# Self-attention and ternary-weight feed-forward layer with residual, two sequences

A Trainium2 kernel in raw Bass, and a series of changes to it. Each change is traced through the code, then its result is given.

The kernel normalises each 512-token group twice, transposes both results on the tensor engine, and computes the query, value and hidden projections group by group, with fp32 values split into bf16 parts. The scalar engine evacuates PSUM and applies Gelu, the vector engine forms the remainders of the splits and adds the value bias, and the pool engine builds the residual and stages the values. The attention phase then runs per head: one pass finds row maxima, a second feeds `Exp` on the scalar engine, and `pv_block` accumulates values and row sums. The last phase divides by the sums, projects, adds the residual and stores. Every engine has its own instruction list, and counting semaphores alone order their accesses to the shared SBUF tiles and PSUM banks.

## The inputs

The reference program's inputs, by name, type and shape:

~~~text
L0_attn_x: float32 [2, 2048, 256]
L0_attn_ln1_g: float32 [256]
L0_attn_ln1_b: float32 [256]
L0_attn_w_in: float32 [768, 256]
L0_attn_b_in: float32 [768]
L0_attn_w_out: float32 [256, 256]
L0_attn_b_out: float32 [256]
L0_ffn_W1: float32 [1024, 256]
L0_ffn_b1: float32 [1024]
L0_ffn_W2: float32 [256, 1024]
L0_ffn_b2: float32 [256]
~~~

## The kernel

This version passes the check below.

~~~python
from contextlib import ExitStack
import concourse.bass as bass
from concourse import mybir
F32 = mybir.dt.float32
BF16 = mybir.dt.bfloat16
ALU = mybir.AluOpType
ACT = mybir.ActivationFunctionType
AX = mybir.AxisListType
ds = bass.ds
P = 128
EPS = 1e-5
BANK = 512
KEY_PARTS = (0, 1, 2, 0, 1, 0)
QRY_PARTS = (0, 0, 0, 1, 1, 2)
AHEAD = 2
ROT = 3
def wait(eng, sem, value):
    if not isinstance(value, int) or value > 0:
        eng.wait_ge(sem, value)
def attention_ffn(nc, x, ln_g, ln_b, wq_t, wv_t, wo_t, bq, bv, bo, w1_t, b1, w2_t, b2, ident, out):
    NB, L, C = x.shape
    FF = w1_t.shape[1]
    D = 16
    H = C // D
    NH = NB * H
    KC = C // P
    KF = FF // P
    NBLK = L // P
    NCH = L // BANK
    TG = BANK // P
    NT = NB * L // P
    NG = NT // TG
    GB = NG // NB
    HC = P // D
    NHALF = 2 * NBLK
    NE = NBLK * NCH
    SPLIT = len(KEY_PARTS) * D
    KROWS = SPLIT + 2
    W = 2 * BANK
    SCALE = 1.0 / float(D) ** 0.5
    assert NCH == 4 and NB == 2 and NH > 2 * ROT
    x_v = x.rearrange("b (g t p) c -> (b g) p t c", t=TG, p=P)
    out_v = out.rearrange("b (g t p) c -> (b g) p t c", t=TG, p=P)
    q_dram = nc.dram_tensor("q_parts", (3, C, NB * L), BF16, kind="Internal").ap()
    o_dram = nc.dram_tensor("o_heads", (NH, NCH, 2 * D, BANK), F32, kind="Internal").ap()
    r_dram = nc.dram_tensor("o_recip", (NH, NCH, BANK), F32, kind="Internal").ap()
    ctx = ExitStack()
    with ctx:
        def sb(name, shape, dt=F32):
            return ctx.enter_context(nc.sbuf_tensor(name, shape, dt))
        def sem(name):
            return ctx.enter_context(nc.semaphore(name))
        wq = sb("wq", [P, KC, C]); wv = sb("wv", [P, KC, C]); wo = sb("wo", [P, KC, C])
        w1 = sb("w1", [P, KC * FF]); w2 = sb("w2", [P, KF * C])
        w1t = sb("w1_ternary", [P, KC, FF], BF16)
        w2t = sb("w2_ternary", [P, KF, C], BF16)
        idf = sb("ident_f32", [P, P]); idb = sb("ident_bf16", [P, P], BF16)
        ones = sb("ones", [P, P])
        g_col = sb("g_col", [P, KC]); b_col = sb("b_col", [P, KC])
        bq_col = sb("bq_col", [P, KC]); b1_col = sb("b1_col", [P, KF])
        bv_row = sb("bv_row", [P, C]); bo_row = sb("bo_row", [P, C]); b2_row = sb("b2_row", [P, C])
        bias_row = sb("bias_row", [P, C])
        wabs = sb("wabs", [P, 2]); thr = sb("thr", [P, 2]); half = sb("half", [P, 2]); nhalf = sb("nhalf", [P, 2])
        expo = sb("minus_half", [P, TG])
        xin = sb("xin", [P, TG, C]); xn = sb("xn", [P, TG, C]); zn = sb("zn", [P, TG, C])
        stats = sb("stats", [P, TG, 6]); mv = sb("mean_var", [P, TG, 2])
        carrier = sb("wait_carrier", [P, 1])
        eps = sb("eps", [P, TG])
        veps = sb("var_eps", [P, TG]); rstd = sb("rstd", [P, TG])
        x1 = sb("x1", [P, KC, BANK], BF16); x2 = sb("x2", [P, KC, BANK], BF16); x3 = sb("x3", [P, KC, BANK], BF16)
        xr = sb("x_rest", [P, KC, BANK])
        zt = sb("zt", [P, KC, BANK])
        qf = sb("qf", [P, KC, BANK]); qr = sb("q_rest", [P, KC, BANK])
        qp = sb("q_split", [P, KC, 3, BANK], BF16)
        hid = sb("hidden", [P, KF, BANK])
        hid3 = sb("hidden3", [P, KF, BANK], BF16)
        hp = [w1[:, :].bitcast(BF16).rearrange("p (f n) -> p f n", f=KF),
              w2[:, :].bitcast(BF16).rearrange("p (f n) -> p f n", f=KF), hid3]
        below = hid3[:, :, :].rearrange("p f n -> p (f n)").bitcast(F32)
        f2 = sb("ffn_out", [P, TG, C])
        resid = sb("resid", [P, NT, C])
        v_all = sb("v_all", [P, NT, C])
        key = [sb(f"key{i}", [P, L], BF16) for i in range(ROT)]
        qry = [sb(f"qry{i}", [P, L], BF16) for i in range(ROT)]
        vst = sb("v_ones", [P, NBLK, 2 * D])
        prob = [w1, w2]
        part_max = sb("part_max", [P, NBLK, 2]); neg_max = sb("neg_max", [P, NBLK])
        max_split = sb("max_split", [P, 2, NBLK], BF16)
        max_rows = sb("max_rows", [2 * NBLK, P], BF16)
        o_sb = xin[:, 0:2, :].rearrange("p t c -> p (t c)")
        sums, rsum = ([z[0:H * NCH, 2 * b:2 * b + 2, :].rearrange("p t c -> p (t c)") for b in range(NB)]
                      for z in (xn, zn))
        ot = [hid[:, KC * i:KC * (i + 1), :] for i in range(2)]
        rb = [hid[:, KC * (i + 2):KC * (i + 3), :] for i in range(2)]
        on = [xr, qf]
        y = [z[:, :, :].rearrange("p k (t c) -> p (k t) c", c=C) for z in (zt, qr)]
        ps = ctx.enter_context(nc.psum_tensor("ps", [P, 8 * BANK], F32))
        def bank(b, n=1):
            return ps[:, b * BANK:(b + n) * BANK]
        tr_x = [bank(0), bank(1)]
        tr_z = [bank(2), bank(3)]
        pq = [bank(4), bank(5)]
        pf = [bank(6), bank(7)]
        pa = [bank(0, 2), bank(2, 2)]
        pb = [bank(4), bank(5)]
        pb_last = [bank(4), bank(5), bank(0), bank(1)]
        pv = bank(6)
        pm = bank(7)[:, 0:P // 2].bitcast(BF16)
        py = [bank(0), bank(1)]
        s_id = sem("ident_loaded"); s_col = sem("columns_loaded"); s_row = sem("rows_loaded")
        s_wq = sem("wq_loaded"); s_wv = sem("wv_loaded"); s_wo = sem("wo_loaded")
        s_w = [sem("w1_loaded"), sem("w2_loaded")]
        s_c = sem("ones_done"); s_pc = sem("pool_constants"); s_x = sem("x_loaded"); s_idb = sem("ident_bf16_done")
        s_wa = sem("weight_abs_sums"); s_wp = sem("weight_scales"); s_wd = sem("weight_dve")
        s_ln = sem("ln_dve"); s_rs = sem("ln_pool"); s_xb = sem("x_plus_bias")
        s_tr = sem("transposed"); s_x1 = sem("x1"); s_xr = sem("x_rest_done"); s_x2 = sem("x2"); s_x3 = sem("x3")
        s_z = sem("zt_done"); s_q = sem("q_psum"); s_qa = sem("q_biased"); s_qr = sem("q_rest_done")
        s_q2 = sem("q2"); s_q3 = sem("q3"); s_qs = sem("q_stored"); s_v = sem("v_psum"); s_vd = sem("v_done")
        s_h = sem("hidden_psum"); s_g = sem("gelu_done"); s_hr = sem("hidden_rest"); s_h2 = sem("hidden2"); s_h3 = sem("hidden3_done");
        s_f = sem("ffn_psum"); s_fe = sem("ffn_evacuated")
        s_ra = sem("resid_done")
        s_ld = [sem(f"head_loaded{i}") for i in range(ROT)]; s_a = sem("pass_a"); s_r = sem("row_max"); s_m = sem("max_dve")
        s_mt = sem("max_transposed"); s_mc = sem("max_copied"); s_mr = sem("max_rows_in_place")
        s_b = sem("pass_b"); s_e = sem("exp_done"); s_vs = sem("v_staged"); s_pv = sem("pv_done")
        s_o = sem("o_evacuated"); s_os = sem("o_stored")
        s_sl = sem("sums_loaded"); s_rc = sem("recip_done"); s_rw = sem("recip_stored")
        s_ol = [sem(f"o_loaded{i}") for i in range(2)]; s_on = sem("o_normalised"); s_y = sem("y_psum"); s_yd = sem("y_done")
        s_out = [sem(f"out_stored{i}") for i in range(2)]
        def a_half(eng, h, v, a):
            n = a % 2
            wait(eng, s_r, NHALF * h + a - 1)
            blk, half_ = a // 2, a % 2
            for j in range(2):
                col = half_ * W + j * BANK
                mm = eng.matmul(pa[n][:, j * BANK:(j + 1) * BANK], key[v][0:SPLIT, blk * P:(blk + 1) * P],
                                qry[v][0:SPLIT, col:col + BANK], start=True, stop=True)
            mm.then_inc(s_a, 1)
        def max_transpose(eng, h):
            eng.wait_ge(s_m, 3 * h + 3)
            wait(eng, s_mc, h)
            eng.transpose(pm[0:2 * NBLK, 0:P], max_split[:, :, :].rearrange("p s k -> p (s k)"), idb[:, :]).then_inc(s_mt, 1)
        def pv_block(eng, h, kb):
            eng.wait_ge(s_e, NE * h + NCH * (kb + 1))
            if kb % (NBLK // 2) == 0:
                eng.wait_ge(s_vs, 2 * h + 1 + kb // (NBLK // 2))
            if kb == 0:
                wait(eng, s_o, h)
            for c in range(NCH):
                mm = eng.matmul(pv[32 * c:32 * c + 2 * D, :], vst[:, kb, :],
                                prob[kb % 2][:, c * BANK:(c + 1) * BANK],
                                start=(kb == 0), stop=(kb == NBLK - 1))
            mm.then_inc(s_pv, 1)
        def b_chunk(eng, h, v, kb, c, ring):
            i = NCH * kb + c
            if i == 0:
                eng.wait_ge(s_mr, 16 * (h + 1))
            if ring is pb or i < 2:
                wait(eng, s_e, NE * h + i - 1)
            elif i >= len(ring):
                wait(eng, s_e, NE * h + i + 1 - len(ring))
            eng.matmul(ring[i % len(ring)], key[v][0:KROWS, kb * P:(kb + 1) * P],
                       qry[v][0:KROWS, c * BANK:(c + 1) * BANK], start=True, stop=True).then_inc(s_b, 1)
        def pe_head(eng, j, k):
            h = j * ROT + k
            first, left = isinstance(h, int) and h == 0, NH - 1 - h if isinstance(h, int) else ROT
            ring = pb if left else pb_last
            if not left:
                eng.wait_ge(s_r, NHALF * NH)
            for kb in range(NBLK):
                b_chunk(eng, h, k % ROT, kb, 0, ring)
                b_chunk(eng, h, k % ROT, kb, 1, ring)
                if kb > 0:
                    pv_block(eng, h, kb - 1)
                elif not first:
                    pv_block(eng, h - 1, NBLK - 1)
                b_chunk(eng, h, k % ROT, kb, 2, ring)
                b_chunk(eng, h, k % ROT, kb, 3, ring)
                ahead = 1 + (kb + AHEAD) // NBLK
                if left >= ahead:
                    blk = (kb + AHEAD) % NBLK
                    if blk == 0:
                        eng.wait_ge(s_ld[(k + ahead) % ROT], 96 * (j + (k + ahead) // ROT + 1))
                    a_half(eng, h + ahead, (k + ahead) % ROT, 2 * blk)
                    a_half(eng, h + ahead, (k + ahead) % ROT, 2 * blk + 1)
                if kb == NBLK - AHEAD and left >= 1:
                    max_transpose(eng, h + 1)
            if left == 0:
                pv_block(eng, h, NBLK - 1)
        block = ctx.enter_context(nc.Block())
        @block.sync
        def _(sp):
            sp.dma_start(xin[:, :, :], x_v[0]).then_inc(s_x, 16)
            for dst, src, s in ((wq, wq_t, s_wq), (wv, wv_t, s_wv), (wo, wo_t, s_wo)):
                sp.dma_start(dst[:, :, :], src.rearrange("(k p) n -> p k n", p=P)).then_inc(s, 16)
            def store_q(g):
                sp.wait_ge(s_q3, KC * (g + 1))
                for k in range(KC):
                    sp.dma_start(q_dram[:, k * P:(k + 1) * P, ds(g * BANK, BANK)].rearrange("s p n -> p s n"),
                                 qp[:, k, :, :]).then_inc(s_qs, 16)
            with sp.Fori(1, NG) as g:
                sp.wait_ge(s_ln, 6 * g)
                sp.wait_ge(s_xb, g)
                sp.dma_start(xin[:, :, :], x_v[ds(g, 1)].rearrange("o p t c -> (o p) t c")).then_inc(s_x, 16)
                store_q(g - 1)
            def load_head(h, v):
                b, hh = h // H, h % H
                src = q_dram[:, ds(hh * D, D), ds(b * L, L)]
                sp.dma_start(key[v][0:3 * D, :], src).then_inc(s_ld[v], 16)
                sp.dma_start(key[v][3 * D:5 * D, :], src[0:2]).then_inc(s_ld[v], 16)
                sp.dma_start(key[v][5 * D:6 * D, :], src[0]).then_inc(s_ld[v], 16)
                at = 0
                for part, times in ((0, 3), (1, 2), (2, 1)):
                    one = src[part:part + 1].to_broadcast((times, D, L)) if times > 1 else src[part]
                    sp.dma_start(qry[v][at * D:(at + times) * D, :], one).then_inc(s_ld[v], 16)
                    at += times
            def max_rows_in(h, v):
                sp.wait_ge(s_mc, h + 1)
                sp.dma_start(qry[v][SPLIT:KROWS, :].rearrange("s (k p) -> s k p", p=P), max_rows[:, :]).then_inc(s_mr, 16)
            def store_o(h):
                sp.wait_ge(s_o, h + 1)
                sp.dma_start(o_dram[ds(h, 1)].rearrange("h c r n -> (h c r) n"), o_sb).then_inc(s_os, 16)
            load_head(0, 0)
            load_head(1, 1)
            store_q(NG - 1)
            sp.wait_ge(s_qs, 16 * KC * NG)
            max_rows_in(0, 0)
            load_head(2, 2)
            max_rows_in(1, 1)
            def sp_head(h, i):
                sp.wait_ge(s_b, NE * h)
                load_head(h + 2, (i + 2) % ROT)
                store_o(h - 1)
                max_rows_in(h + 1, (i + 1) % ROT)
            n_it = (NH - 3) // ROT
            with sp.Fori(0, n_it) as j:
                for u in range(ROT):
                    sp_head(j * ROT + (u + 1), u + 1)
            for h in range(1 + n_it * ROT, NH):
                if h + 2 < NH:
                    sp_head(h, h)
                else:
                    store_o(h - 1)
                    if h + 1 < NH:
                        max_rows_in(h + 1, (h + 1) % ROT)
            def spread_recip(b):
                sp.dma_start(sums[b], o_dram[b * H:(b + 1) * H, :, D, :].rearrange("h c n -> (h c) n")).then_inc(s_sl, 16)
                sp.wait_ge(s_rc, b + 1)
                sp.dma_start(r_dram[b * H:(b + 1) * H].rearrange("h c n -> (h c) n"), rsum[b]).then_inc(s_rw, 16)
                sp.wait_ge(s_rw, 16 * (b + 1))
            def load_o(b):
                for c in range(NCH):
                    g = b * NCH + c
                    wait(sp, s_on, KC * (g - 1))
                    for k in range(KC):
                        h0 = b * H + k * HC
                        sp.dma_start(ot[c % 2][:, k, :], o_dram[ds(h0, HC), c, 0:D, :]).then_inc(s_ol[c % 2], 16)
                        sp.dma_start(rb[c % 2][:, k, :],
                                     r_dram[ds(h0, HC), c:c + 1, :].to_broadcast((HC, D, BANK))).then_inc(s_ol[c % 2], 16)
            sp.wait_ge(s_os, 16 * (NH - 1))
            spread_recip(0)
            load_o(0)
            store_o(NH - 1)
            sp.wait_ge(s_os, 16 * NH)
            spread_recip(1)
            load_o(1)
            for i in range(2):
                sp.wait_ge(s_out[i], 16 * NG // 2)
        @block.gpsimd
        def _(pool):
            sets = [(expo[:, :], -0.5), (eps[:, :], EPS), (vst[:, :, :], 1.0)] + [(k[SPLIT:P, :], 1.0) for k in key]
            for n, (dst, value) in enumerate(sets):
                pool.memset(dst, value).then_inc(s_pc, 1)
                pool.wait_ge(s_pc, n + 1)
            pool.wait_ge(s_row, 48)
            pool.tensor_tensor(bias_row[:, :], bo_row[:, :], b2_row[:, :], ALU.add).then_inc(s_row, 1)
            pool.wait_ge(s_row, 49)
            def group(g, add=True):
                for n in range(2):
                    pool.wait_ge(s_ln, 6 * g + 3 * n + 2)
                    pool.tensor_tensor(veps[:, :], mv[:, :, 1], eps[:, :], ALU.add).then_inc(s_rs, 1)
                    pool.wait_ge(s_rs, 4 * g + 2 * n + 1)
                    pool.tensor_tensor(rstd[:, :], veps[:, :], expo[:, :], ALU.pow).then_inc(s_rs, 1)
                for t in range(TG):
                    last = pool.tensor_tensor(resid[:, ds(g * TG + t, 1), :].rearrange("p o c -> p (o c)"),
                                              xin[:, t, :], bias_row[:, :], ALU.add)
                last.then_inc(s_xb, 1)
                if add:
                    add_ffn(g - 2)
            def add_ffn(g):
                pool.wait_ge(s_fe, 2 * (g + 1))
                pool.wait_ge(s_xb, g + 1)
                pool.tensor_tensor(resid[:, ds(g * TG, TG), :], resid[:, ds(g * TG, TG), :], f2[:, :, :],
                                   ALU.add).then_inc(s_ra, 1)
            group(0, add=False)
            group(1, add=False)
            with pool.Fori(2, NG) as g:
                group(g)
            def stage(h, n):
                b, hh = h // H, h % H
                k0 = n * NBLK // 2
                pool.tensor_copy(vst[:, k0:k0 + NBLK // 2, 0:D],
                                 v_all[:, ds(b * NBLK + k0, NBLK // 2), ds(hh * D, D)]).then_inc(s_vs, 1)
            pool.wait_ge(s_vd, TG * NG)
            stage(0, 0)
            stage(0, 1)
            add_ffn(NG - 2)
            add_ffn(NG - 1)
            with pool.Fori(1, NH) as h:
                for n in range(2):
                    pool.wait_ge(s_pv, NBLK * h - NBLK // 2 * (1 - n))
                    stage(h, n)
        @block.vector
        def _(dve):
            dve.memset(ones[:, :], 1.0).then_inc(s_c, 1)
            def ternary(j, src, dst):
                n = 4 * j
                dve.wait_ge(s_wp, j + 1)
                dve.tensor_scalar(thr[:, j:j + 1], pf[j][:, 0:1], 1.0 / (FF * C), 1e-8,
                                  ALU.mult, ALU.max).then_inc(s_wd, 1)
                dve.wait_ge(s_wd, n + 1)
                dve.tensor_scalar(half[:, j:j + 1], thr[:, j:j + 1], 0.5, None, ALU.mult)
                dve.tensor_scalar(nhalf[:, j:j + 1], thr[:, j:j + 1], -0.5, None, ALU.mult).then_inc(s_wd, 1)
                dve.wait_ge(s_wd, n + 2)
                dve.tensor_scalar(below, src[:, :], nhalf[:, j:j + 1], None, ALU.is_lt).then_inc(s_wd, 1)
                dve.wait_ge(s_wd, n + 3)
                dve.scalar_tensor_tensor(out=dst[:, :, :].rearrange("p k n -> p (k n)"), in0=src[:, :],
                                         scalar=half[:, j:j + 1], in1=below, op0=ALU.is_gt,
                                         op1=ALU.subtract).then_inc(s_wd, 1)
            def norm(g, n, src, dst):
                base = 6 * g + 3 * n
                for t in range(TG):
                    last = dve.bn_stats(stats[:, t, :], src[:, t, :])
                last.then_inc(s_ln, 1)
                dve.wait_ge(s_ln, base + 1)
                dve.memset(carrier[:, :], 0.0)
                for t in range(TG):
                    last = dve.bn_aggr(mv[:, t, :], stats[:, t, :])
                last.then_inc(s_ln, 1)
                dve.wait_ge(s_ln, base + 2)
                dve.wait_ge(s_rs, 4 * g + 2 * n + 2)
                for t in range(TG):
                    last = dve.tensor_scalar(dst[:, t, :], src[:, t, :], mv[:, t, 0:1], rstd[:, t:t + 1],
                                             ALU.subtract, ALU.mult)
                last.then_inc(s_ln, 1)
                dve.wait_ge(s_ln, base + 3)
            def norms(g):
                dve.wait_ge(s_x, 16 * (g + 1))
                wait(dve, s_tr, g)
                norm(g, 0, xin, xn)
                norm(g, 1, xn, zn)
            def operands(g):
                dve.wait_ge(s_tr, g + 1)
                wait(dve, s_x2, KC * g)
                for k in range(KC):
                    dve.wait_ge(s_x1, KC * g + k + 1)
                    dve.tensor_tensor(xr[:, k, :], tr_x[k], x1[:, k, :], ALU.subtract).then_inc(s_xr, 1)
                wait(dve, s_v, 2 * g)
                for k in range(KC):
                    dve.tensor_scalar(zt[:, k, :], tr_z[k], g_col[:, k:k + 1], b_col[:, k:k + 1],
                                      ALU.mult, ALU.add).then_inc(s_z, 1)
                for k in range(KC):
                    dve.wait_ge(s_x2, KC * g + k + 1)
                    dve.tensor_tensor(x3[:, k, :], xr[:, k, :], x2[:, k, :], ALU.subtract).then_inc(s_x3, 1)
            def results(g, rows=None):
                wait(dve, s_qs, 16 * KC * g)
                for k in range(KC):
                    dve.wait_ge(s_qa, 2 * (KC * g + k + 1))
                    dve.tensor_tensor(qr[:, k, :], qf[:, k, :], qp[:, k, 0, :], ALU.subtract).then_inc(s_qr, 1)
                for k in range(KC):
                    dve.wait_ge(s_q2, KC * g + k + 1)
                    dve.tensor_tensor(qp[:, k, 2, :], qr[:, k, :], qp[:, k, 1, :], ALU.subtract).then_inc(s_q3, 1)
                for t in range(TG):
                    dve.wait_ge(s_v, 2 * g + t // 2 + 1)
                    dve.tensor_tensor(v_all[:, ds(g * TG + t, 1), :].rearrange("p o c -> p (o c)"),
                                      pq[t // 2][:, (t % 2) * C:(t % 2 + 1) * C], bv_row[:, :], ALU.add).then_inc(s_vd, 1)
                def rest(i):
                    dve.wait_ge(s_g, 2 * (KF * g + 2 * i + 2))
                    dve.tensor_tensor(hid[:, 2 * i:2 * i + 2, :], hid[:, 2 * i:2 * i + 2, :],
                                      hp[0][:, 2 * i:2 * i + 2, :], ALU.subtract).then_inc(s_hr, 1)
                def third(i):
                    dve.wait_ge(s_h2, KF // 2 * g + i + 1)
                    dve.tensor_tensor(hp[2][:, 2 * i:2 * i + 2, :], hid[:, 2 * i:2 * i + 2, :],
                                      hp[1][:, 2 * i:2 * i + 2, :], ALU.subtract).then_inc(s_h3, 1)
                rest(0)
                for i in range(1, KF // 2):
                    if rows:
                        rows(4)
                    rest(i)
                    third(i - 1)
                third(KF // 2 - 1)
            def half_max(h, a):
                dve.wait_ge(s_a, NHALF * h + a + 1)
                dve.tensor_reduce(part_max[:, a // 2, a % 2:a % 2 + 1], pa[a % 2], AX.X, ALU.max).then_inc(s_r, 1)
            def split_max(h):
                dve.wait_ge(s_r, NHALF * (h + 1))
                dve.tensor_reduce(neg_max[:, :], part_max[:, :, :], AX.X, ALU.max, negate=True).then_inc(s_m, 1)
                wait(dve, s_mt, h)
                dve.wait_ge(s_m, 3 * h + 1)
                dve.tensor_copy(max_split[:, 0, :], neg_max[:, :]).then_inc(s_m, 1)
                dve.wait_ge(s_m, 3 * h + 2)
                dve.tensor_tensor(max_split[:, 1, :], neg_max[:, :], max_split[:, 0, :], ALU.subtract).then_inc(s_m, 1)
            dve.wait_ge(s_id, 16)
            dve.tensor_copy(idb[:, :], idf[:, :]).then_inc(s_idb, 1)
            norms(0)
            dve.wait_ge(s_col, 64)
            operands(0)
            ternary(0, w1, w1t)
            ternary(1, w2, w2t)
            norms(1)
            dve.wait_ge(s_row, 49)
            results(0)
            with dve.Fori(1, NG - 1) as g:
                operands(g)
                norms(g + 1)
                results(g)
            operands(NG - 1)
            halves = iter(range(NHALF))
            def first_rows(n):
                for _ in range(n):
                    half_max(0, next(halves))
            results(NG - 1, first_rows)
            first_rows(NHALF - 4 * (KF // 2 - 1))
            split_max(0)
            with dve.Fori(1, NH) as h:
                for a in range(NHALF):
                    half_max(h, a)
                split_max(h)
            def recip(b):
                dve.wait_ge(s_sl, 16 * (b + 1))
                dve.reciprocal(rsum[b], sums[b]).then_inc(s_rc, 1)
            def add_resid(g, i, stored):
                wait(dve, s_out[i], 16 * stored)
                for t in range(0, TG, 2):
                    dve.wait_ge(s_y, 2 * g + t // 2 + 1)
                    dve.tensor_tensor(y[i][:, t:t + 2, :], py[t // 2].rearrange("p (t c) -> p t c", t=2),
                                      resid[:, ds(g * TG + t, 2), :], ALU.add).then_inc(s_yd, 1)
            def normalise(b, first):
                for c in range(NCH):
                    g = b * NCH + c
                    if first and c == 2:
                        recip(1)
                    dve.wait_ge(s_ol[c % 2], 32 * KC * (b * NCH // 2 + c // 2 + 1))
                    wait(dve, s_y, 2 * (g - 1))
                    for k in range(KC):
                        dve.tensor_tensor(on[c % 2][:, k, :], ot[c % 2][:, k, :], rb[c % 2][:, k, :],
                                          ALU.mult).then_inc(s_on, 1)
                    if c > 0 or not first:
                        add_resid(g - 1, (c - 1) % 2, b * (NCH // 2) + (c - 1) // 2)
            recip(0)
            normalise(0, True)
            with dve.Fori(1, NB) as b:
                normalise(b, False)
            add_resid(NG - 1, (NG - 1) % 2, (NG - 1) // 2)
        @block.scalar
        def _(act):
            act.dma_start(idf[:, :], ident).then_inc(s_id, 16)
            act.dma_start(w1[:, :].rearrange("p (k n) -> p k n", k=KC), w1_t.rearrange("(k p) n -> p k n", p=P)).then_inc(s_w[0], 16)
            for dst, src in ((g_col, ln_g), (b_col, ln_b), (bq_col, bq), (b1_col, b1)):
                act.dma_start(dst[:, :], src).then_inc(s_col, 16)
            act.dma_start(w2[:, :].rearrange("p (k n) -> p k n", k=KF), w2_t.rearrange("(k p) n -> p k n", p=P)).then_inc(s_w[1], 16)
            for dst, src in ((bv_row, bv), (bo_row, bo), (b2_row, b2)):
                act.dma_start(dst[:, :], src.to_broadcast((P, C))).then_inc(s_row, 16)
            def abs_sum(j, w):
                act.wait_ge(s_w[j], 16)
                act.activation(hid[:, KF // 2 * j:KF // 2 * (j + 1), :].rearrange("p f n -> p (f n)"), w[:, :], ACT.Abs,
                               accum_out=wabs[:, j:j + 1]).then_inc(s_wa, 1)
            abs_sum(0, w1)
            abs_sum(1, w2)
            act.wait_ge(s_col, 64)
            def group(g, first):
                act.wait_ge(s_tr, g + 1)
                wait(act, s_h, KF * g)
                for k in range(KC):
                    act.activation(x1[:, k, :], tr_x[k], ACT.Copy).then_inc(s_x1, 1)
                for k in range(KC):
                    act.wait_ge(s_xr, KC * g + k + 1)
                    act.activation(x2[:, k, :], xr[:, k, :], ACT.Copy).then_inc(s_x2, 1)
                if not first:
                    ffn_out(g - 1)
                    act.wait_ge(s_q3, KC * g)
                    act.wait_ge(s_qs, 16 * KC * g)
                for k in range(KC):
                    act.wait_ge(s_q, KC * g + k + 1)
                    act.activation(qf[:, k, :], pq[k], ACT.Identity, bias=bq_col[:, k:k + 1]).then_inc(s_qa, 1)
                    act.activation(qp[:, k, 0, :], pq[k], ACT.Identity, bias=bq_col[:, k:k + 1]).then_inc(s_qa, 1)
                for k in range(KC):
                    act.wait_ge(s_qr, KC * g + k + 1)
                    act.activation(qp[:, k, 1, :], qr[:, k, :], ACT.Copy).then_inc(s_q2, 1)
                wait(act, s_h3, KF // 2 * g)
                for f in range(KF):
                    act.wait_ge(s_h, KF * g + f + 1)
                    act.activation(hid[:, f, :], pf[f % 2], ACT.Gelu, bias=b1_col[:, f:f + 1]).then_inc(s_g, 1)
                    if first and f == 0:
                        act.wait_ge(s_wd, 8)
                    act.activation(hp[0][:, f, :], pf[f % 2], ACT.Gelu, bias=b1_col[:, f:f + 1]).then_inc(s_g, 1)
                    if f % 2 and f > 1:
                        second(g, f // 2 - 1)
                second(g, KF // 2 - 1)
            def second(g, i):
                act.wait_ge(s_hr, KF // 2 * g + i + 1)
                act.activation(hp[1][:, 2 * i:2 * i + 2, :], hid[:, 2 * i:2 * i + 2, :], ACT.Copy).then_inc(s_h2, 1)
            def ffn_out(g):
                for j in range(2):
                    act.wait_ge(s_f, 2 * g + j + 1)
                    if j == 0:
                        wait(act, s_ra, g)
                    act.activation(f2[:, 2 * j:2 * j + 2, :].rearrange("p t c -> p (t c)"), pf[j],
                                   ACT.Copy).then_inc(s_fe, 1)
            group(0, True)
            with act.Fori(1, NG) as g:
                group(g, False)
            ffn_out(NG - 1)
            def evacuate(h):
                act.wait_ge(s_pv, NBLK * (h + 1))
                wait(act, s_os, 16 * h)
                act.activation(o_sb, pv, ACT.Copy).then_inc(s_o, 1)
            def copy_max(h):
                act.wait_ge(s_mt, h + 1)
                wait(act, s_mr, 16 * h)
                act.activation(max_rows[:, :], pm[0:2 * NBLK, 0:P], ACT.Copy).then_inc(s_mc, 1)
            def head(h, first=False, last=False):
                for kb in range(NBLK):
                    for c in range(NCH):
                        act.wait_ge(s_b, NE * h + NCH * kb + c + 1)
                        if c == 0 and not (first and kb < 2):
                            act.wait_ge(s_pv, NBLK * h + kb - 1)
                        ring = pb_last if last else pb
                        act.activation(prob[kb % 2][:, c * BANK:(c + 1) * BANK], ring[c % len(ring)], ACT.Exp,
                                       scale=SCALE).then_inc(s_e, 1)
                        if kb == 0 and c == 1 and not first:
                            evacuate(h - 1)
                    if kb == NBLK - AHEAD and not last:
                        copy_max(h + 1)
            copy_max(0)
            head(0, first=True)
            with act.Fori(1, NH - 1) as h:
                head(h)
            head(NH - 1, last=True)
            evacuate(NH - 1)
            with act.Fori(0, NB) as b:
                for c in range(NCH):
                    g = b * NCH + c
                    act.wait_ge(s_yd, 2 * (g + 1))
                    act.dma_start(out_v[ds(g, 1)].rearrange("o p t c -> (o p) t c"), y[c % 2]).then_inc(s_out[c % 2], 16)
        @block.tensor
        def _(pe):
            def ffn_down(g, t, between=None):
                for f in range(KF):
                    for i in range(3):
                        mm = pe.matmul(pf[t // 2][:, (t % 2) * C:(t % 2 + 1) * C], hp[i][:, f, t * P:(t + 1) * P],
                                       w2t[:, f, :], start=(f == 0 and i == 0), stop=(f == KF - 1 and i == 2))
                    if f == KF - 1 and t % 2:
                        mm.then_inc(s_f, 1)
                    if between and f % 2:
                        between()
            def group(g, between=None):
                pe.wait_ge(s_ln, 6 * g + 6)
                wait(pe, s_z, KC * g)
                wait(pe, s_xr, KC * g)
                for src, dst in ((xn, tr_x), (zn, tr_z)):
                    for k in range(KC):
                        for t in range(TG):
                            mm = pe.transpose(dst[k][:, t * P:(t + 1) * P], src[:, t, k * P:(k + 1) * P], idf[:, :])
                mm.then_inc(s_tr, 1)
                first = isinstance(g, int) and g == 0
                if not first:
                    pe.wait_ge(s_h3, KF // 2 * g)
                    for t in range(TG):
                        ffn_down(g - 1, t)
                wait(pe, s_vd, TG * g)
                for o in range(KC):
                    for k in range(KC):
                        if o == 0:
                            pe.wait_ge(s_z, KC * g + k + 1)
                        mm = pe.matmul(pq[o], wq[:, k, o * P:(o + 1) * P], zt[:, k, :], start=(k == 0), stop=(k == KC - 1))
                    mm.then_inc(s_q, 1)
                if first:
                    for j in range(2):
                        pe.wait_ge(s_wa, j + 1)
                        pe.matmul(pf[j][:, 0:1], ones[:, :], wabs[:, j:j + 1], start=True, stop=True).then_inc(s_wp, 1)
                    pe.wait_ge(s_wd, 5)
                def hidden(f, between=None):
                    if f < 2:
                        wait(pe, s_fe, 2 * (g - 1) + f + 1)
                    else:
                        pe.wait_ge(s_g, 2 * (KF * g + f - 1))
                    for k in range(KC):
                        for i, part in enumerate((x1, x2, x3)):
                            mm = pe.matmul(pf[f % 2], w1t[:, k, f * P:(f + 1) * P], part[:, k, :],
                                           start=(k == 0 and i == 0), stop=(k == KC - 1 and i == 2))
                        if k == KC - 1:
                            mm.then_inc(s_h, 1)
                        if between:
                            between()
                pe.wait_ge(s_x3, KC * (g + 1))
                hidden(0)
                hidden(1)
                if first:
                    pe.wait_ge(s_wv, 16)
                pe.wait_ge(s_qa, 2 * KC * (g + 1))
                for t in range(TG):
                    for k in range(KC):
                        mm = pe.matmul(pq[t // 2][:, (t % 2) * C:(t % 2 + 1) * C], zt[:, k, t * P:(t + 1) * P],
                                       wv[:, k, :], start=(k == 0), stop=(k == KC - 1))
                    if t % 2:
                        mm.then_inc(s_v, 1)
                for f in range(2, KF):
                    hidden(f, between)
            pe.wait_ge(s_id, 16)
            pe.wait_ge(s_c, 1)
            pe.wait_ge(s_pc, 3 + ROT)
            pe.wait_ge(s_wq, 16)
            group(0)
            with pe.Fori(1, NG - 1) as g:
                group(g)
            halves = iter([(0, a) for a in range(NHALF)] + [(1, a) for a in range(2 * AHEAD)])
            def first_a():
                h, a = next(halves, (None, None))
                if h is None:
                    return
                if (h, a) == (0, 0):
                    pe.wait_ge(s_z, KC * NG)
                    pe.wait_ge(s_xr, KC * NG)
                if a == 0:
                    pe.wait_ge(s_ld[h], 96)
                a_half(pe, h, h, a)
            group(NG - 1, first_a)
            pe.wait_ge(s_h3, KF // 2 * NG)
            for t in range(TG):
                ffn_down(NG - 1, t, first_a)
            for _ in range(NHALF):
                first_a()
            pe.wait_ge(s_idb, 1)
            pe.wait_ge(s_fe, 2 * NG)
            max_transpose(pe, 0)
            pe_head(pe, 0, 0)
            n_it = (NH - 3) // ROT
            with pe.Fori(0, n_it) as j:
                for k in range(1, ROT + 1):
                    pe_head(pe, j, k)
            for h in range(1 + n_it * ROT, NH):
                pe_head(pe, 0, h)
            pe.wait_ge(s_wo, 16)
            def project(b):
                for c in range(NCH):
                    g = b * NCH + c
                    pe.wait_ge(s_on, KC * (g + 1))
                    for t in range(TG):
                        if t % 2 == 0:
                            wait(pe, s_yd, 2 * g + t // 2 - 1)
                        for k in range(KC):
                            mm = pe.matmul(py[t // 2][:, (t % 2) * C:(t % 2 + 1) * C], on[c % 2][:, k, t * P:(t + 1) * P],
                                           wo[:, k, :], start=(k == 0), stop=(k == KC - 1))
                        if t % 2:
                            mm.then_inc(s_y, 1)
            project(0)
            with pe.Fori(1, NB) as b:
                project(b)
def kernel(L0_attn_x, L0_attn_ln1_g, L0_attn_ln1_b, L0_attn_w_in, L0_attn_b_in, L0_attn_w_out, L0_attn_b_out,
           L0_ffn_W1, L0_ffn_b1, L0_ffn_W2, L0_ffn_b2):
    import numpy as np
    import concourse.bacc as bacc
    from concourse.bass_utils import run_bass_kernel_spmd
    c = L0_attn_x.shape[2]
    def array(a):
        return np.ascontiguousarray(np.asarray(a))
    def columns(v):
        return array(np.asarray(v).reshape(-1, P).T)
    w_in, b_in = np.asarray(L0_attn_w_in), np.asarray(L0_attn_b_in)
    arrays = {
        "x": array(L0_attn_x),
        "ln_g": columns(L0_attn_ln1_g), "ln_b": columns(L0_attn_ln1_b),
        "wq_t": array(w_in[0:c].T), "wv_t": array(w_in[2 * c:3 * c].T), "wo_t": array(np.asarray(L0_attn_w_out).T),
        "bq": columns(b_in[0:c]), "bv": array(b_in[None, 2 * c:3 * c]), "bo": array(np.asarray(L0_attn_b_out)[None, :]),
        "w1_t": array(np.asarray(L0_ffn_W1).T), "b1": columns(L0_ffn_b1),
        "w2_t": array(np.asarray(L0_ffn_W2).T), "b2": array(np.asarray(L0_ffn_b2)[None, :]),
        "ident": np.eye(P, dtype=np.float32),
    }
    nc = bacc.Bacc("TRN2", target_bir_lowering=False, num_devices=1)
    args = [nc.dram_tensor(f"in_{n}", a.shape, mybir.dt.from_np(a.dtype), kind="ExternalInput").ap()
            for n, a in arrays.items()]
    out = nc.dram_tensor("out", tuple(L0_attn_x.shape), F32, kind="ExternalOutput").ap()
    attention_ffn(nc, *args, out)
    r = run_bass_kernel_spmd(nc, [{f"in_{n}": a for n, a in arrays.items()}], core_ids=[0])
    return r.results[0]["out"]
~~~

## The check

Each version is built for the chip and then run in the instruction-level simulator with its race detector on. The run must end, and the outputs must be finite and agree with the reference within bounds. A version can fail by a data race (a PSUM bank conflict among them), a semaphore race, a deadlock, NaN or inf, wrong values, a read of memory that it has not written, or a refusal by the build. The simulator fills memory that was never written with NaN and refuses most reads of bytes that still belong to an earlier tile.

## Change 1, to the kernel above

~~~diff
--- before.py
+++ after.py
@@ -116,7 +116,7 @@
         s_tr = sem("transposed"); s_x1 = sem("x1"); s_xr = sem("x_rest_done"); s_x2 = sem("x2"); s_x3 = sem("x3")
         s_z = sem("zt_done"); s_q = sem("q_psum"); s_qa = sem("q_biased"); s_qr = sem("q_rest_done")
         s_q2 = sem("q2"); s_q3 = sem("q3"); s_qs = sem("q_stored"); s_v = sem("v_psum"); s_vd = sem("v_done")
-        s_h = sem("hidden_psum"); s_g = sem("gelu_done"); s_hr = sem("hidden_rest"); s_h2 = sem("hidden2"); s_h3 = sem("hidden3_done");
+        s_h = sem("hidden_psum"); s_g = sem("gelu_done"); s_hr = sem("hidden_rest"); s_h2 = [sem("hidden2_even"), sem("hidden2_odd")]; s_h3 = sem("hidden3_done");
         s_f = sem("ffn_psum"); s_fe = sem("ffn_evacuated")
         s_ra = sem("resid_done")
         s_ld = [sem(f"head_loaded{i}") for i in range(ROT)]; s_a = sem("pass_a"); s_r = sem("row_max"); s_m = sem("max_dve")
@@ -369,16 +369,15 @@
                 for k in range(KC):
                     dve.wait_ge(s_q2, KC * g + k + 1)
                     dve.tensor_tensor(qp[:, k, 2, :], qr[:, k, :], qp[:, k, 1, :], ALU.subtract).then_inc(s_q3, 1)
-                for t in range(TG):
-                    dve.wait_ge(s_v, 2 * g + t // 2 + 1)
-                    dve.tensor_tensor(v_all[:, ds(g * TG + t, 1), :].rearrange("p o c -> p (o c)"),
-                                      pq[t // 2][:, (t % 2) * C:(t % 2 + 1) * C], bv_row[:, :], ALU.add).then_inc(s_vd, 1)
                 def rest(i):
                     dve.wait_ge(s_g, 2 * (KF * g + 2 * i + 2))
                     dve.tensor_tensor(hid[:, 2 * i:2 * i + 2, :], hid[:, 2 * i:2 * i + 2, :],
                                       hp[0][:, 2 * i:2 * i + 2, :], ALU.subtract).then_inc(s_hr, 1)
+                    if i % 2:
+                        dve.wait_ge(s_hr, KF // 2 * g + i + 1)
+                        dve.tensor_copy(hp[1][:, 2 * i:2 * i + 2, :], hid[:, 2 * i:2 * i + 2, :]).then_inc(s_h2[1], 1)
                 def third(i):
-                    dve.wait_ge(s_h2, KF // 2 * g + i + 1)
+                    dve.wait_ge(s_h2[i % 2], KF // 4 * g + i // 2 + 1)
                     dve.tensor_tensor(hp[2][:, 2 * i:2 * i + 2, :], hid[:, 2 * i:2 * i + 2, :],
                                       hp[1][:, 2 * i:2 * i + 2, :], ALU.subtract).then_inc(s_h3, 1)
                 rest(0)
@@ -388,6 +387,10 @@
                     rest(i)
                     third(i - 1)
                 third(KF // 2 - 1)
+                for t in range(TG):
+                    dve.wait_ge(s_v, 2 * g + t // 2 + 1)
+                    dve.tensor_tensor(v_all[:, ds(g * TG + t, 1), :].rearrange("p o c -> p (o c)"),
+                                      pq[t // 2][:, (t % 2) * C:(t % 2 + 1) * C], bv_row[:, :], ALU.add).then_inc(s_vd, 1)
             def half_max(h, a):
                 dve.wait_ge(s_a, NHALF * h + a + 1)
                 dve.tensor_reduce(part_max[:, a // 2, a % 2:a % 2 + 1], pa[a % 2], AX.X, ALU.max).then_inc(s_r, 1)
@@ -493,12 +496,11 @@
                     if first and f == 0:
                         act.wait_ge(s_wd, 8)
                     act.activation(hp[0][:, f, :], pf[f % 2], ACT.Gelu, bias=b1_col[:, f:f + 1]).then_inc(s_g, 1)
-                    if f % 2 and f > 1:
+                    if f % 4 == 3:
                         second(g, f // 2 - 1)
-                second(g, KF // 2 - 1)
             def second(g, i):
                 act.wait_ge(s_hr, KF // 2 * g + i + 1)
-                act.activation(hp[1][:, 2 * i:2 * i + 2, :], hid[:, 2 * i:2 * i + 2, :], ACT.Copy).then_inc(s_h2, 1)
+                act.activation(hp[1][:, 2 * i:2 * i + 2, :], hid[:, 2 * i:2 * i + 2, :], ACT.Copy).then_inc(s_h2[0], 1)
             def ffn_out(g):
                 for j in range(2):
                     act.wait_ge(s_f, 2 * g + j + 1)
@@ -595,6 +597,8 @@
                 pe.wait_ge(s_x3, KC * (g + 1))
                 hidden(0)
                 hidden(1)
+                for f in range(2, KF):
+                    hidden(f, between)
                 if first:
                     pe.wait_ge(s_wv, 16)
                 pe.wait_ge(s_qa, 2 * KC * (g + 1))
@@ -604,8 +608,6 @@
                                        wv[:, k, :], start=(k == 0), stop=(k == KC - 1))
                     if t % 2:
                         mm.then_inc(s_v, 1)
-                for f in range(2, KF):
-                    hidden(f, between)
             pe.wait_ge(s_id, 16)
             pe.wait_ge(s_c, 1)
             pe.wait_ge(s_pc, 3 + ROT)
~~~

This change gives the odd `hp[1]` copies to the vector engine, splits `s_h2` into two semaphores, and moves the V matmuls and `v_all` adds behind the hidden layer. Two things are to be checked: whether each `s_h2` count reaches what `third` waits for only after its own `hp[1]` pair is written, and whether `first_a` and `first_rows` still advance together in the last group.

With `KF = 8` there are four pairs. `second` runs at `f = 3` and `f = 7` for pairs 0 and 2 and raises `s_h2[0]` twice a group; `rest(1)` and `rest(3)` copy pairs 1 and 3 and raise `s_h2[1]` twice. `third(i)` waits on its own writer's semaphore for `KF // 4 * g + i // 2 + 1`: 2g + 1 for pairs 0 and 1, 2g + 2 for pairs 2 and 3. Each writer goes in pair order and waits on `s_hr` for its `hid` pair first, the vector engine for its own subtract too. Each count therefore follows the write it stands for.

In the last group `f = 2` to `7` call `first_a` twice each, 12 halves, and three `rows(4)` consume 12. The four halves before `rest(i)` come from `hidden(2i)` and `hidden(2i + 1)`, which need Gelu only through `2i - 1`. `a_half` waits for `s_r` at `a - 1`, so neither side outruns the other. The V matmuls follow, waiting on `s_qa` alone, and raise `s_v` before `first_a` needs `s_r` at 13, which `first_rows` supplies behind the adds.

Verdict: it passes the check.

Result: the version passed the check.

## Change 2, on top of change 1

~~~diff
--- before.py
+++ after.py
@@ -366,9 +366,6 @@
                 for k in range(KC):
                     dve.wait_ge(s_qa, 2 * (KC * g + k + 1))
                     dve.tensor_tensor(qr[:, k, :], qf[:, k, :], qp[:, k, 0, :], ALU.subtract).then_inc(s_qr, 1)
-                for k in range(KC):
-                    dve.wait_ge(s_q2, KC * g + k + 1)
-                    dve.tensor_tensor(qp[:, k, 2, :], qr[:, k, :], qp[:, k, 1, :], ALU.subtract).then_inc(s_q3, 1)
                 def rest(i):
                     dve.wait_ge(s_g, 2 * (KF * g + 2 * i + 2))
                     dve.tensor_tensor(hid[:, 2 * i:2 * i + 2, :], hid[:, 2 * i:2 * i + 2, :],
@@ -381,6 +378,9 @@
                     dve.tensor_tensor(hp[2][:, 2 * i:2 * i + 2, :], hid[:, 2 * i:2 * i + 2, :],
                                       hp[1][:, 2 * i:2 * i + 2, :], ALU.subtract).then_inc(s_h3, 1)
                 rest(0)
+                for k in range(KC):
+                    dve.wait_ge(s_q2, KC * g + k + 1)
+                    dve.tensor_tensor(qp[:, k, 2, :], qr[:, k, :], qp[:, k, 1, :], ALU.subtract).then_inc(s_q3, 1)
                 for i in range(1, KF // 2):
                     if rows:
                         rows(4)
@@ -486,9 +486,6 @@
                     act.wait_ge(s_q, KC * g + k + 1)
                     act.activation(qf[:, k, :], pq[k], ACT.Identity, bias=bq_col[:, k:k + 1]).then_inc(s_qa, 1)
                     act.activation(qp[:, k, 0, :], pq[k], ACT.Identity, bias=bq_col[:, k:k + 1]).then_inc(s_qa, 1)
-                for k in range(KC):
-                    act.wait_ge(s_qr, KC * g + k + 1)
-                    act.activation(qp[:, k, 1, :], qr[:, k, :], ACT.Copy).then_inc(s_q2, 1)
                 wait(act, s_h3, KF // 2 * g)
                 for f in range(KF):
                     act.wait_ge(s_h, KF * g + f + 1)
@@ -496,6 +493,10 @@
                     if first and f == 0:
                         act.wait_ge(s_wd, 8)
                     act.activation(hp[0][:, f, :], pf[f % 2], ACT.Gelu, bias=b1_col[:, f:f + 1]).then_inc(s_g, 1)
+                    if f == 1:
+                        for k in range(KC):
+                            act.wait_ge(s_qr, KC * g + k + 1)
+                            act.activation(qp[:, k, 1, :], qr[:, k, :], ACT.Copy).then_inc(s_q2, 1)
                     if f % 4 == 3:
                         second(g, f // 2 - 1)
             def second(g, i):
~~~

This change moves the second query part on the scalar engine behind the `f == 1` Gelu calls and the third part on the vector engine behind `rest(0)`. Two things are to be checked: whether the waits on `s_g`, `s_qr` and `s_q2` between the two engines form no cycle, and whether `s_q3` still covers every part of `qp` before `store_q` reads it.

Per group the scalar engine now raises `s_qa`, runs Gelu for `f = 0` and `1`, waits on `s_qr`, and raises `s_q2`. The vector engine waits on `s_qa`, raises `s_qr`, waits in `rest(0)` for `s_g` at `2 * (KF * g + 2)`, and then waits on `s_q2`. The Gelu calls for these two values of `f` need `hidden(0)` and `hidden(1)`, which wait on no `s_g`. `s_qr` is raised ahead of `rest(0)`, so the scalar copies wait on nothing behind it, and `s_q2` follows. `second(g, 0)` needs `s_hr` from `rest(0)`, ahead of the moved loop. In the last group `rows(4)` stands behind that loop and may hold the tensor engine in `hidden(3)`, which the copies at `f == 1` do not need. The waits form no cycle.

Each `s_q3` increment belongs to a third part whose line waited for `s_q2` at `KC * g + k + 1`, the second part of that `k`. The first part was covered when the vector engine waited for `s_qa` at `2 * (KC * g + k + 1)`. `store_q` waits for `KC * (g + 1)`, both values of `k`. In the next group both writers wait on `s_qs` before touching `qp`.

Verdict: it passes the check.

Result: the version passed the check.

## Change 3, on top of change 2

~~~diff
--- before.py
+++ after.py
@@ -486,6 +486,9 @@
                     act.wait_ge(s_q, KC * g + k + 1)
                     act.activation(qf[:, k, :], pq[k], ACT.Identity, bias=bq_col[:, k:k + 1]).then_inc(s_qa, 1)
                     act.activation(qp[:, k, 0, :], pq[k], ACT.Identity, bias=bq_col[:, k:k + 1]).then_inc(s_qa, 1)
+                for k in range(KC):
+                    act.wait_ge(s_qr, KC * g + k + 1)
+                    act.activation(qp[:, k, 1, :], qr[:, k, :], ACT.Copy).then_inc(s_q2, 1)
                 wait(act, s_h3, KF // 2 * g)
                 for f in range(KF):
                     act.wait_ge(s_h, KF * g + f + 1)
~~~

This change adds a loop that writes `qp[:, k, 1, :]` ahead of the Gelu loop on the scalar engine, and keeps the one at `f == 1`. Two things are to be checked: whether the `s_q2` count per group agrees with the wait for `KC * g + k + 1`, and whether no write of `qp[:, k, 1, :]` can overlap its read by the vector engine or `store_q`.

With `KC = 2`, `s_q2` rises twice ahead of the Gelu loop and twice at `f == 1`: four per group against waits of 2g + 1 and 2g + 2. Those waits never cover the late copies of their own group. The early ones are covered anyway, because `rest(0)` waits on Gelu calls that follow them in the scalar queue.

In group 0 the early and the late copy write the same `qp[:, 0, 1, :]`. Up to the late one the scalar engine waits on `s_h` from `hidden(0)` and `hidden(1)`, on `s_wd` from `ternary`, and on `s_qr`, whose subtracts follow `s_qa`. The newest scalar instruction these confirm is the `qp[:, k, 0, :]` call for `k = 1`, just ahead of the early copy. The waits of other engines that see that copy, on `s_g` and `s_q2`, lead back to the scalar engine only behind the late copy, so the two writes of `q_split` are unordered: a data race.

The late copy is also unordered against the reads of the vector engine and `store_q`, but those come only after `rest(0)`. Both copies take the same unchanged `qr`, so a chip would hold the same bytes; only the detector's rule is broken.

Verdict: it fails with a data race.

Result: the version failed with a data race.

~~~text
RaceCondition: Single-core race (core 0)
WRITE(q_split) without proper synchronization with prior op WRITE(q_split) which is Activation instruction #21, but this WRITE is only synchronized with Activation instructions through #20.
Prior Instruction I-1204 : ACT Activation wait:S[q_rest_done]>=1 out=[dt.bfloat16@q_split_set+512:[[3072, 128], [1, 512]]] in=[dt.float32@q_rest_set:[[1024, 128], [1, 512]], 0, 1, 0] func=ActivationFunctionType.Copy  update:S[q2]++1
Current Instruction I-1215 : ACT Activation wait:S[q_rest_done]>=1 out=[dt.bfloat16@q_split_set+512:[[3072, 128], [1, 512]]] in=[dt.float32@q_rest_set:[[1024, 128], [1, 512]], 0, 1, 0] func=ActivationFunctionType.Copy  update:S[q2]++1
~~~

## Change 4, to the kernel above

~~~diff
--- before.py
+++ after.py
@@ -388,6 +388,10 @@
                     rest(i)
                     third(i - 1)
                 third(KF // 2 - 1)
+                for t in range(TG):
+                    dve.wait_ge(s_v, 2 * g + t // 2 + 1)
+                    dve.tensor_tensor(v_all[:, ds(g * TG + t, 1), :].rearrange("p o c -> p (o c)"),
+                                      pq[t // 2][:, (t % 2) * C:(t % 2 + 1) * C], bv_row[:, :], ALU.add).then_inc(s_vd, 1)
             def half_max(h, a):
                 dve.wait_ge(s_a, NHALF * h + a + 1)
                 dve.tensor_reduce(part_max[:, a // 2, a % 2:a % 2 + 1], pa[a % 2], AX.X, ALU.max).then_inc(s_r, 1)
~~~

This change adds a loop of `v_all` adds at the end of `results` and keeps the existing one ahead of `rest`. Two things are to be checked: whether `v_all` has its final values when the pool engine passes its wait for `s_vd` at `TG * NG`, and whether the tensor engine's wait for `s_vd` at `TG * g` holds back writes to `pq` until every add has read it.

`NCH == 4` and `NB == 2` give `NBLK = 16`, `TG = 4`, `NG = 8`. Each group now raises `s_vd` by 8, so the pool engine's threshold of 32 is reached with the last add of group 3. `stage(0, 0)` and `stage(0, 1)` read blocks 0 to 15, exactly groups 0 to 3, by then written twice. Later `stage` calls wait on `s_pv`, which needs `s_mr` and so `split_max(0)`, behind every add. The second add does not accumulate; it rewrites `pq` plus `bv_row`. The two writes are ordered: the last `third` waits on `s_h2`, for which the scalar engine waited on `s_hr` from a `rest` behind the first adds.

The wait for `s_vd` at `TG * g` is met by half of the increments and no longer covers the second adds. The first matmul into `pq` of group `g` also waits for `s_z` at `KC * g + 1`, raised in `operands(g)`, which follows `results(g - 1)` on the in-order vector queue. After the last group banks 4 and 5 are next written by `b_chunk`, behind `s_mr`. No write of `pq` can overtake an add.

Verdict: it passes the check.

Result: the version passed the check.
